# A change to a kernel

A Trainium2 kernel in Tile for eight cores. Each change is traced through the code before it is run; then its result is given, and at the end why.

## The inputs

From the reference program:

~~~python
kernel_name = 'mk_xattn_ffn_d1_seqx_r4_b6be1d'
~~~

The reference program's inputs, by name, type and shape, before any split over the cores:

~~~text
x: bfloat16 [8, 512, 256]
ctx_1024: bfloat16 [8, 64, 256]
L0_xattn_Wq: bfloat16 [256, 16, 64]
L0_xattn_bq: bfloat16 [16, 64]
L0_xattn_Wk: bfloat16 [256, 16, 64]
L0_xattn_bk: bfloat16 [16, 64]
L0_xattn_Wv: bfloat16 [256, 16, 64]
L0_xattn_bv: bfloat16 [16, 64]
L0_xattn_Wo: bfloat16 [16, 64, 256]
L0_xattn_bo: bfloat16 [256]
L0_ffn_wq: bfloat16 [256, 256]
L0_ffn_wk: bfloat16 [256, 256]
L0_ffn_wv: bfloat16 [256, 256]
L0_ffn_wo: bfloat16 [256, 256]
L0_ffn_w1: bfloat16 [256, 1024]
L0_ffn_w2: bfloat16 [1024, 256]
L0_ffn_w3: bfloat16 [256, 1024]
L0_ffn_attn_norm_w: bfloat16 [256]
L0_ffn_ff_norm_w: bfloat16 [256]
L0_ffn_moe_norm_w: bfloat16 [256]
L0_ffn_router_w: bfloat16 [256, 8]
L0_ffn_ew1: bfloat16 [8, 256, 256]
L0_ffn_ew2: bfloat16 [8, 256, 256]
L0_ffn_ew3: bfloat16 [8, 256, 256]
~~~

## The kernel

This version passes the check below.

~~~python
from concourse import mybir
F32 = mybir.dt.float32
BF = mybir.dt.bfloat16
AF = mybir.ActivationFunctionType
ALU = mybir.AluOpType
AX = mybir.AxisListType
EPS = 1e-5
def input_shard_spec():
    b = ("core_a", "core_b", "hbm")
    return {"x": (b, None, None), "ctx_1024": (b, None, None)}
def kernel(tc, ins, outs):
    nc = tc.nc
    with nc.allow_low_precision(reason="bf16 operands, fp32 accumulation"):
        with tc.manual_schedule(), tc.sbuf_pool(name="sb", bufs=1) as sb, tc.sbuf_pool(name="wk", bufs=2) as wk, tc.psum_pool(
            name="ps", bufs=1
        ) as ps, tc.tile_pool(name="dr", bufs=1, space=_dram()) as dr:
            _body(tc, nc, ins, outs, sb, wk, ps, dr)
def _dram():
    from concourse import bass
    return bass.MemoryType.DRAM
def _body(tc, nc, ins, outs, sb, wk, ps, dr):
    mm = nc.tensor.matmul
    v = nc.vector
    act = nc.scalar.activation
    gp = nc.gpsimd
    out = outs[0]
    def W(n):
        return ins["L0_" + n]
    made = {}
    def T(shape, dt, name, **k):
        if name not in made:
            made[name] = sb.tile(shape, dt, name=name, **k)
        return made[name]
    def PS(shape=(128, 512), dt=F32):
        return ps.tile(list(shape), dt, name="psb", tag="B", bufs=8)
    dma = nc.sync.dma_start
    x = T([128, 4, 256], BF, "x")
    ctx = T([64, 256], BF, "ctx")
    b24 = T([24, 128], BF, "b24")
    wqx = T([128, 2, 1024], BF, "wqx", tag="s1")
    wkx = T([128, 2, 1024], BF, "wkx", tag="s0")
    wvx = T([128, 2, 1024], BF, "wvx", tag="s2")
    wox = T([128, 8, 256], BF, "wox", tag="s4")
    bob = T([128, 256], BF, "bob")
    dma(out=x[:], in_=ins["x"][:].rearrange("o (a p) d -> p (o a) d", p=128))
    dma(out=ctx[:], in_=ins["ctx_1024"][0])
    for i, n in enumerate(("bq", "bk", "bv")):
        dma(out=b24[8 * i : 8 * i + 8, :], in_=W("xattn_" + n)[:].rearrange("(j t) e -> j (t e)", t=2))
    for t, n in ((wqx, "Wq"), (wkx, "Wk"), (wvx, "Wv")):
        dma(out=t[:], in_=W("xattn_" + n)[:].rearrange("(k p) h e -> p k (h e)", p=128))
    dma(out=wox[:], in_=W("xattn_Wo")[:].rearrange("h e m -> (h e) m").rearrange("(j p) m -> p j m", p=128))
    dma(out=bob[:], in_=W("xattn_bo")[:].partition_broadcast(128))
    def ldw(name, n, k, m):
        t = T([128, k, m], BF, n)
        dma(out=t[:], in_=W(name)[:].rearrange("(k p) m -> p k m", p=128))
        return t
    wq = ldw("ffn_wq", "wq", 2, 256)
    wkk = ldw("ffn_wk", "wkk", 2, 256)
    wv = ldw("ffn_wv", "wv", 2, 256)
    rw = ldw("ffn_router_w", "rw", 2, 8)
    wo = ldw("ffn_wo", "wo", 2, 256)
    ew1 = T([128, 16, 256], BF, "ew1")
    ew3 = T([128, 16, 256], BF, "ew3")
    ew2 = T([128, 16, 256], BF, "ew2")
    nw = T([128, 3, 256], BF, "nw")
    for hh in range(2):
        for t, n in ((ew1, "ffn_ew1"), (ew3, "ffn_ew3")):
            dma(out=t[:, 8 * hh : 8 * hh + 8, :], in_=W(n)[4 * hh : 4 * hh + 4].rearrange("e (k p) m -> p (e k) m", p=128))
    for i, n in enumerate(("attn_norm_w", "ff_norm_w", "moe_norm_w")):
        dma(out=nw[:, i, :], in_=W("ffn_" + n)[:].partition_broadcast(128))
    w1 = ldw("ffn_w1", "w1", 2, 1024)
    w3 = ldw("ffn_w3", "w3", 2, 1024)
    w2 = ldw("ffn_w2", "w2", 8, 256)
    dma(out=ew2[:], in_=W("ffn_ew2")[:].rearrange("e (k p) m -> p (e k) m", p=128))
    u32 = mybir.dt.uint32
    nhalf = T([128, 4], F32, "nhalf")
    v.memset(nhalf[:], -0.5)
    warm = T([128, 1], F32, "warm")
    act(warm[:], nhalf[:, 0:1], AF.Exp)
    ident = T([128, 128], BF, "ident")
    gp.memset(ident[:], 0.0)
    gp.affine_select(out=ident[:], in_=ident[:], compare_op=ALU.not_equal, fill=1.0, base=0,
                     pattern=[[-1, 128]], channel_multiplier=1)
    KBD = T([128, 8, 128], BF, "KBD")
    VBD = T([128, 8, 128], BF, "VBD")
    v.memset(KBD[:].rearrange("p a b -> p (a b)").bitcast(u32), 0)
    v.memset(VBD[:].rearrange("p a b -> p (a b)").bitcast(u32), 0)
    E2 = T([128, 2], BF, "E2")
    v.memset(E2[:], 0.0)
    v.memset(E2[0:64, 0:1], 1.0)
    v.memset(E2[64:128, 1:2], 1.0)
    VA = T([128, 4, 16, 17], BF, "VA")
    v.memset(VA[:, :, :, 16:17], 1.0)
    st = T([128, 4, 6], F32, "st")
    mv = T([128, 4, 2], F32, "mv")
    rs1 = T([128, 4], F32, "rs1")
    for a in range(4):
        v.bn_stats(st[:, a, :], x[:, a, :])
    for a in range(4):
        v.bn_aggr(mv[:, a, :], st[:, a, :])
        if a % 2:
            c = slice(a - 1, a + 1)
            v.tensor_scalar_add(rs1[:, c], mv[:, c, 1], EPS)
            gp.tensor_tensor(rs1[:, c], rs1[:, c], nhalf[:, 0:2], ALU.pow)
    SEL = T([16, 8, 128], BF, "SEL")
    gp.memset(SEL[:], 0.0)
    selv = SEL[:].rearrange("h j (a b) -> h (j a) b", a=2)
    gp.affine_select(out=selv, in_=selv, compare_op=ALU.not_equal, fill=1.0, base=0, pattern=[[-1, 16], [0, 64]], channel_multiplier=1)
    pc = PS((128, 2, 64), BF)
    for k in range(2):
        nc.tensor.transpose(pc[:, k, :], ctx[:, k * 128 : k * 128 + 128], ident[:64, :64])
    ctxT = T([128, 2, 64], BF, "ctxT")
    nc.scalar.copy(ctxT[:], pc[:])
    pb = PS((128, 24), BF)
    nc.tensor.transpose(pb[:], b24[:], ident[:24, :24])
    bT = T([128, 24], BF, "bT")
    nc.scalar.copy(bT[:], pb[:])
    wqT = T([128, 8, 256], BF, "wqT", tag="s3")
    for half in range(2):
        pw = PS((128, 4, 256), BF)
        for jj in range(4):
            j = half * 4 + jj
            for k in range(2):
                nc.tensor.transpose(pw[:, jj, k * 128 : k * 128 + 128], wqx[:, k, j * 128 : j * 128 + 128], ident[:])
        nc.scalar.copy(wqT[:, half * 4 : half * 4 + 4, :], pw[:])
    def kv_mm(wt):
        pk = PS((128, 8, 64))
        for j in range(8):
            for k in range(2):
                mm(pk[:, j, :], lhsT=wt[:, k, j * 128 : j * 128 + 128], rhs=ctxT[:, k, :], start=(k == 0), stop=(k == 1))
        return pk
    def kv_ev(pk, bcol, BD):
        for hh in range(2):
            s = slice(64 * hh, 64 * hh + 64)
            v.tensor_tensor(BD[s, :, 64 * hh : 64 * hh + 64], pk[s], bT[s, bcol : bcol + 8].unsqueeze(2).to_broadcast([64, 8, 64]), ALU.add)
    xn1 = T([128, 4, 256], BF, "xn1", tag="s5")
    xn1T = T([128, 2, 512], BF, "xn1T")
    def xn1_half(hf):
        for a in (2 * hf, 2 * hf + 1):
            v.tensor_scalar(xn1[:, a, :], x[:, a, :], mv[:, a, 0:1], rs1[:, a : a + 1], ALU.subtract, ALU.mult)
        pt = PS((128, 2, 256), BF)
        for k in range(2):
            for aa in range(2):
                nc.tensor.transpose(pt[:, k, aa * 128 : aa * 128 + 128], xn1[:, 2 * hf + aa, k * 128 : k * 128 + 128], ident[:])
        v.tensor_copy(xn1T[:, :, hf * 256 : hf * 256 + 256], pt[:])
    xn1_half(0)
    pk = kv_mm(wkx)
    kv_ev(pk, 8, KBD)
    xn1_half(1)
    M = T([128, 2, 1024], BF, "M")
    for half in range(2):
        for k in range(2):
            pm = PS()
            for jj in range(4):
                j = half * 4 + jj
                mm(pm[:, jj * 128 : jj * 128 + 128], lhsT=wqT[:, j, k * 128 : k * 128 + 128], rhs=KBD[:, j, :], start=True, stop=True)
            if k == 0:
                nc.scalar.copy(M[:, k, half * 512 : half * 512 + 512], pm[:])
            else:
                v.tensor_copy(M[:, k, half * 512 : half * 512 + 512], pm[:])
    pbs = PS((128, 8))
    for j in range(8):
        mm(pbs[:, j : j + 1], lhsT=KBD[:, j, :], rhs=bT[:, j : j + 1], start=True, stop=True)
    bsc = T([128, 8], F32, "bsc")
    v.tensor_scalar_mul(bsc[:], pbs[:], 0.125)
    xb = T([128, 4, 256], F32, "xb")
    for a in range(4):
        gp.tensor_tensor(xb[:, a, :], x[:, a, :], bob[:], ALU.add)
    P8k = T([128, 4096], BF, "P8k")
    P1 = P8k[:].rearrange("p (a b c) -> p a b c", a=2, b=8)
    N = T([128, 8, 256], BF, "N")
    pss = [None, None]
    shift = {}
    def xs_pair(hf, jp):
        sc = PS((128, 2, 256))
        for t in range(2):
            j = 2 * jp + t
            for k in range(2):
                mm(sc[:, t, :], lhsT=M[:, k, j * 128 : j * 128 + 128], rhs=xn1T[:, k, hf * 256 : hf * 256 + 256], start=(k == 0), stop=(k == 1 and not shift))
            if shift:
                mm(sc[:, t, :], lhsT=SEL[:, j, :], rhs=shift["x"][:, hf * 256 : hf * 256 + 256], start=False, stop=True)
        for t in range(2):
            j = 2 * jp + t
            act(P1[:, hf, j, :], sc[:, t, :], AF.Exp, bias=bsc[:, j : j + 1], scale=0.125)
    def xs_sum(hf, jp):
        if pss[hf] is None:
            pss[hf] = PS((128, 2, 16))
        for t in range(2):
            j = 2 * jp + t
            for aa in range(2):
                mm(pss[hf][:, aa, 2 * j : 2 * j + 2], lhsT=P1[:, hf, j, aa * 128 : aa * 128 + 128], rhs=E2[:], start=True, stop=True)
    def n_mm(jj):
        pn = PS((128, 2, 256))
        for t in range(2):
            mm(pn[:, t, :], lhsT=VBD[:, 2 * jj + t, :], rhs=wox[:, 2 * jj + t, :], start=True, stop=True)
        nc.scalar.copy(N[:, 2 * jj : 2 * jj + 2, :], pn[:])
    rall = T([128, 8, 16], F32, "rall")
    r1 = rall[:, 0:4, :]
    r1b = T([128, 4, 16], BF, "r1b")
    rT = T([16, 512], BF, "rT")
    def xr(hf):
        c = slice(2 * hf, 2 * hf + 2)
        v.reciprocal(r1[:, c], pss[hf][:])
        v.tensor_copy(r1b[:, c], r1[:, c])
        prt = PS((16, 256), BF)
        for aa in range(2):
            nc.tensor.transpose(prt[:, aa * 128 : aa * 128 + 128], r1b[:, 2 * hf + aa, :], ident[:])
        v.tensor_copy(rT[:, hf * 256 : hf * 256 + 256], prt[:])
    def xnorm(hf, jp):
        pbx = PS((128, 2, 256))
        for t in range(2):
            mm(pbx[:, t, :], lhsT=SEL[:, 2 * jp + t, :], rhs=rT[:, hf * 256 : hf * 256 + 256], start=True, stop=True)
        v.tensor_tensor(P1[:, hf, 2 * jp : 2 * jp + 2, :], P1[:, hf, 2 * jp : 2 * jp + 2, :], pbx[:], ALU.mult)
    x2 = T([128, 4, 256], F32, "x2")
    xn2 = T([128, 4, 256], BF, "xn2")
    R = T([128, 4, 256], F32, "R")
    xn2T = T([128, 2, 512], BF, "xn2T")
    st2 = T([128, 4, 6], F32, "st2")
    mv2 = T([128, 4, 2], F32, "mv2")
    rs2 = T([128, 4], F32, "rs2")
    Q = T([128, 2, 512], BF, "Q")
    KE = T([128, 2, 512], BF, "KE")
    KO = T([128, 2, 512], BF, "KO")
    KK = (KE, KO)
    lgs = T([128, 4, 8], F32, "lgs")
    def xout(a):
        hf, aa = a // 2, a % 2
        po = PS((128, 256))
        for j in range(8):
            mm(po[:], lhsT=P1[:, hf, j, aa * 128 : aa * 128 + 128], rhs=N[:, j, :], start=(j == 0), stop=(j == 7))
        v.tensor_tensor(x2[:, a, :], po[:], xb[:, a, :], ALU.add)
        v.bn_stats(st2[:, a, :], x2[:, a, :])
        v.bn_aggr(mv2[:, a, :], st2[:, a, :])
        if aa:
            c = slice(a - 1, a + 1)
            v.tensor_scalar_add(rs2[:, c], mv2[:, c, 1], EPS)
            gp.tensor_tensor(rs2[:, c], rs2[:, c], nhalf[:, 0:2], ALU.pow)
    def ln2(a):
        v.tensor_scalar(xn2[:, a, :], x2[:, a, :], mv2[:, a, 0:1], rs2[:, a : a + 1], ALU.subtract, ALU.mult)
    def ln2t(a):
        pt = PS((128, 2, 128), BF)
        for k in range(2):
            nc.tensor.transpose(pt[:, k, :], xn2[:, a, k * 128 : k * 128 + 128], ident[:])
        nc.scalar.copy(xn2T[:, :, a * 128 : a * 128 + 128], pt[:])
    def qkv(a):
        ts = slice(a * 128, a * 128 + 128)
        pq = PS((128, 4, 128))
        for i, wt in enumerate((wq, wkk)):
            for g in range(2):
                for k in range(2):
                    mm(pq[:, 2 * i + g, :], lhsT=wt[:, k, g * 128 : g * 128 + 128], rhs=xn2T[:, k, ts], start=(k == 0), stop=(k == 1))
        pv = PS((128, 264))
        for k in range(2):
            mm(pv[:, 0:256], lhsT=xn2T[:, k, ts], rhs=wv[:, k, :], start=(k == 0), stop=(k == 1))
        for k in range(2):
            mm(pv[:, 256:264], lhsT=xn2T[:, k, ts], rhs=rw[:, k, :], start=(k == 0), stop=(k == 1))
        nc.scalar.copy(Q[:, :, ts], pq[:, 0:2, :])
        v.tensor_scalar_mul(KO[:, :, ts], pq[:, 2:4, :], mEO[:, 1:2])
        act(KE[:, :, ts], pq[:, 2:4, :], AF.Copy, scale=mEO[:, 0:1])
        v.tensor_copy(VA[:, a, :, 0:16], pv[:, 0:256].rearrange("p (h e) -> p h e", h=16))
        v.tensor_copy(lgs[:, a, :], pv[:, 256:264])
    mEO = T([128, 2], F32, "mEO")
    idv = ident[:].rearrange("p (a c b) -> p c a b", c=2, b=16)
    for c in range(2):
        v.tensor_reduce(mEO[:, c : c + 1], idv[:, c], AX.XY, ALU.add)
    def v_prep():
        kv_ev(kv_mm(wvx), 16, VBD)
    def phase_x(first):
        pss[:] = [None, None]
        for jp in range(4):
            xs_pair(0, jp)
            if jp:
                xs_sum(0, jp - 1)
        xs_pair(1, 0)
        xs_sum(0, 3)
        if first:
            v_prep()
        xs_pair(1, 1)
        xs_sum(1, 0)
        xr(0)
        xs_pair(1, 2)
        xs_sum(1, 1)
        xs_pair(1, 3)
        xs_sum(1, 2)
        xnorm(0, 0)
        if first:
            n_mm(0)
        xnorm(0, 1)
        if first:
            n_mm(1)
        xnorm(0, 2)
        xs_sum(1, 3)
        xnorm(0, 3)
        if first:
            n_mm(2)
            n_mm(3)
        xr(1)
        xout(0)
        xnorm(1, 0)
        xnorm(1, 1)
        xout(1)
        xnorm(1, 2)
        xnorm(1, 3)
        ln2(0)
        ln2(1)
        xout(2)
        ln2t(0)
        ln2t(1)
        xout(3)
        qkv(0)
        ln2(2)
        ln2(3)
        qkv(1)
        ln2t(2)
        ln2t(3)
        for a in range(4):
            gp.tensor_tensor(R[:, a, :], x2[:, a, :], xn2[:, a, :], ALU.add)
    due = {}
    now = [0]
    def later(n, fn):
        due.setdefault(now[0] + n, []).append(fn)
    def tick():
        now[0] += 1
        for fn in due.pop(now[0], []):
            fn()
    h = T([128, 4, 256], BF, "h", tag="s5")
    hT = T([128, 2, 512], BF, "hT")
    junk = T([128, 256], BF, "junk", bufs=2)
    G = T([128, 16, 512], BF, "G")
    y = T([128, 4, 256], BF, "y")
    exps = [0]
    P2 = {}
    def rms(p, wi, tag, done):
        ss = wk.tile([128, 1], F32, name="ss" + tag)
        act(junk[:], p, AF.Square, accum_out=ss[:])
        rr = wk.tile([128, 1], F32, name="rr" + tag)
        t = wk.tile([128, 256], BF, name="t" + tag)
        def one():
            v.tensor_scalar(rr[:], ss[:], 1.0 / 256, EPS, ALU.mult, ALU.add)
            gp.tensor_tensor(rr[:], rr[:], nhalf[:, 0:1], ALU.pow)
        def two():
            v.scalar_tensor_tensor(t[:], p, rr[:], nw[:, wi, :], ALU.mult, ALU.mult)
            done(t)
        later(1, one)
        later(2, two)
    def t_S(a, kt, ip):
        ts = slice(a * 128, a * 128 + 128)
        if a not in P2:
            P2[a] = P8k[:].rearrange("p (a b c) -> p a b c", a=4, b=2) if a == 1 else T([128, 4, a + 1, 512], BF, f"P2_{a}", **({"tag": "s4"} if a == 0 else {}))
        chs = [PS((128, 4, 128)) for _ in range(2)]
        for c in range(4):
            g, par = c // 2, c % 2
            for q in range(2):
                i = ip * 2 + q
                qs = slice(32 * i, 32 * i + 32)
                mm(chs[q][:, c, :], lhsT=KK[par][qs, g, kt * 128 : kt * 128 + 128], rhs=Q[qs, g, ts], start=True, stop=not shift,
                   tile_position=(32 * i, 0))
        if shift:
            for c in range(4):
                for q in range(2):
                    hd = 8 * (c // 2) + 2 * (ip * 2 + q) + c % 2
                    mm(chs[q][:, c, :], lhsT=ident[0:16, hd : hd + 1].to_broadcast([16, 128]), rhs=shift["a"][:, ts], start=False, stop=True)
        for q in range(2):
            i = ip * 2 + q
            act(P2[a][:, i, kt, :], chs[q][:].rearrange("p a b -> p (a b)"), AF.Exp, scale=0.25)
            exps[0] += 1
            if kt == a:
                pv_ = P2[a][:, i, kt, :].rearrange("p (a b) -> p a b", a=4)
                gp.affine_select(out=pv_, in_=pv_, compare_op=ALU.is_ge, fill=0.0, base=0,
                                 pattern=[[0, 4], [1, 128]], channel_multiplier=-1)
    on_ = {}
    def t_AV(a):
        po = PS((128, 16, 17))
        for hd in range(16):
            g, i, par = hd // 8, (hd % 8) // 2, hd % 2
            for kt in range(a + 1):
                mm(po[:, hd, :], lhsT=P2[a][:, i, kt, (2 * g + par) * 128 : (2 * g + par) * 128 + 128], rhs=VA[:, kt, hd, :],
                   start=(kt == 0), stop=(kt == a))
        rc = rall[:, 4 + a, :]
        v.reciprocal(rc, po[:, :, 16])
        on = wk.tile([128, 16, 16], BF, name="on")
        v.tensor_tensor(on[:], po[:, :, 0:16], rc.unsqueeze(2).to_broadcast([128, 16, 16]), ALU.mult)
        on_[a] = on
    def t_T1(a):
        pt = PS((128, 2, 128), BF)
        for k in range(2):
            nc.tensor.transpose(pt[:, k, :], on_[a][:].rearrange("p a b -> p (a b)")[:, k * 128 : k * 128 + 128], ident[:])
        onT = wk.tile([128, 2, 128], BF, name="onT")
        v.tensor_copy(onT[:], pt[:])
        on_[a] = onT
    def t_WO(a):
        pa = PS((128, 256))
        for k in range(2):
            mm(pa[:], lhsT=on_[a][:, k, :], rhs=wo[:, k, :], start=(k == 0), stop=(k == 1))
        def done(t):
            v.tensor_tensor(h[:, a, :], xn2[:, a, :], t[:], ALU.add)
            gp.tensor_tensor(R[:, a, :], R[:, a, :], t[:], ALU.add)
        rms(pa[:], 0, "a", done)
    def t_HT(a):
        pt = PS((128, 2, 128), BF)
        for k in range(2):
            nc.tensor.transpose(pt[:, k, :], h[:, a, k * 128 : k * 128 + 128], ident[:])
        v.tensor_copy(hT[:, :, a * 128 : a * 128 + 128], pt[:])
    wB = T([128, 8, 512], BF, "wB")
    def router():
        m8 = T([128, 4, 8], F32, "m8")
        for a in range(4):
            v.max(m8[:, a, :], lgs[:, a, :])
        le = T([128, 4, 8], F32, "le")
        v.tensor_tensor(le[:], lgs[:], m8[:, :, 0:1].to_broadcast([128, 4, 8]), ALU.subtract)
        ex = T([128, 4, 8], F32, "ex")
        act(ex[:], le[:], AF.Exp)
        sm = T([128, 4], F32, "sm")
        mk = T([128, 4, 8], F32, "mk")
        v.tensor_tensor(mk[:], lgs[:], m8[:, :, 1:2].to_broadcast([128, 4, 8]), ALU.is_ge)
        v.tensor_reduce(sm[:], ex[:], AX.X, ALU.add)
        rsm = T([128, 4], F32, "rsm")
        v.reciprocal(rsm[:], sm[:])
        v.tensor_tensor(mk[:], mk[:], ex[:], ALU.mult)
        gw = T([128, 4, 8], BF, "gw")
        v.tensor_tensor(gw[:], mk[:], rsm[:].unsqueeze(2).to_broadcast([128, 4, 8]), ALU.mult)
        def rest():
            pg = PS((8, 512), BF)
            for a in range(4):
                nc.tensor.transpose(pg[:, a * 128 : a * 128 + 128], gw[:, a, :], ident[:])
            gT = T([8, 512], BF, "gT")
            v.tensor_copy(gT[:], pg[:])
            gd = made.setdefault("gd", None) or dr.tile([8, 512], BF, name="gd")
            made["gd"] = gd
            dma(out=gd[:], in_=gT[:])
            dma(out=wB[:].rearrange("p e t -> p (e t)"), in_=gd[:].rearrange("e t -> (e t)").partition_broadcast(128))
        later(2, rest)
    pend = []
    def t_MA(e, m, silu):
        ph1 = PS()
        ph3 = PS()
        for w_, p_ in ((ew1, ph1), (ew3, ph3)):
            for k in range(2):
                mm(p_[:], lhsT=w_[:, 2 * e + k, m * 128 : m * 128 + 128], rhs=xn2T[:, k, :], start=(k == 0), stop=(k == 1))
        g0 = wk.tile([128, 512], BF, name="g0", bufs=3)
        if silu:
            th = wk.tile([128, 512], BF, name="sl")
            act(th[:], ph1[:], AF.Silu)
        else:
            th = wk.tile([128, 512], F32, name="th")
            act(th[:], ph1[:], AF.Tanh, scale=0.5)
        def two():
            if silu:
                v.tensor_tensor(g0[:], th[:], ph3[:], ALU.mult)
            else:
                u = wk.tile([128, 512], F32, name="u")
                v.scalar_tensor_tensor(u[:], th[:], 1.0, ph1[:], ALU.add, ALU.mult)
                v.scalar_tensor_tensor(g0[:], u[:], 0.5, ph3[:], ALU.mult, ALU.mult)
            gp.tensor_tensor(G[:, 2 * e + m, :], g0[:], wB[:, e, :], ALU.mult)
        later(1, two)
    def t_MB(a, part, st={}):
        if part == 0:
            st[a] = PS((128, 256))
        pm = st[a]
        for i in range(8 * part, 8 * part + 8):
            mm(pm[:], lhsT=G[:, i, a * 128 : a * 128 + 128], rhs=ew2[:, i, :], start=(i == 0), stop=(i == 15))
        if part:
            rms(pm[:], 2, "m", lambda t: gp.tensor_tensor(R[:, a, :], R[:, a, :], t[:], ALU.add))
    G2 = {}
    def t_F1(a, q):
        ts = slice(a * 128, a * 128 + 128)
        if q == 0:
            G2[a] = T([128, 8, 128], BF, f"G2_{a % 3}")
        p1 = PS((128, 4, 128))
        p3 = PS((128, 4, 128))
        for w_, p_ in ((w1, p1), (w3, p3)):
            for c in range(4):
                m = q * 4 + c
                for k in range(2):
                    mm(p_[:, c, :], lhsT=w_[:, k, m * 128 : m * 128 + 128], rhs=hT[:, k, ts], start=(k == 0), stop=(k == 1))
        sl = wk.tile([128, 4, 128], BF, name="sl")
        act(sl[:], p1[:], AF.Silu)
        later(1, lambda: v.tensor_tensor(G2[a][:, q * 4 : q * 4 + 4, :], sl[:], p3[:], ALU.mult))
    def t_F2(a):
        pf = PS((128, 256))
        for m in range(8):
            mm(pf[:], lhsT=G2[a][:, m, :], rhs=w2[:, m, :], start=(m == 0), stop=(m == 7))
        def done(t):
            v.tensor_tensor(y[:, a, :], R[:, a, :], t[:], ALU.add)
            later(1, lambda: send(a))
        rms(pf[:], 1, "f", done)
    every = [T([128, 8, 256], BF, f"every{a}", tag=f"s{a}") for a in range(4)]
    flag = T([1, 1], mybir.dt.int32, "flag")
    ones1 = T([128, 1], BF, "ones1")
    gp.memset(ones1[:], 1.0)
    def range_check():
        ra = rall[:].rearrange("p a b -> p (a b)")
        ok = T([128, 128], BF, "ok")
        v.tensor_scalar(ok[:], ra, 1e-18, None, ALU.is_ge)
        v.scalar_tensor_tensor(ok[:], ra, 1e18, ok[:], ALU.is_le, ALU.mult)
        pc = PS((1, 128))
        mm(pc[:], lhsT=ones1[:], rhs=ok[:], start=True, stop=True)
        fs = T([1, 1], F32, "fs")
        v.tensor_reduce(fs[:], pc[:], AX.X, ALU.add)
        v.tensor_copy(flag[:], fs[:])
    def neg_max_T(mx, dst):
        mb_ = T([128, 4, 16], BF, "mxb")
        v.tensor_scalar_mul(mb_[:], mx[:], -1.0)
        pt = PS((16, 512), BF)
        for a in range(4):
            nc.tensor.transpose(pt[:, a * 128 : a * 128 + 128], mb_[:, a, :], ident[:])
        v.tensor_copy(dst[:], pt[:])
    def true_max_x():
        mx = T([128, 4, 16], F32, "mx")
        shift["x"] = T([16, 512], BF, "nmx")
        onef = T([1, 128], F32, "onef")
        v.memset(onef[:], 1.0)
        brow = T([1, 512], F32, "brow")
        for hh in range(2):
            pb = PS((1, 512))
            for jj in range(4):
                j = 4 * hh + jj
                mm(pb[:, jj * 128 : jj * 128 + 128], lhsT=bT[:, j : j + 1], rhs=KBD[:, j, :], start=True, stop=True)
            v.tensor_copy(brow[:], pb[:])
            for a in range(4):
                p = PS((128, 8, 64))
                pf = p[:].rearrange("p a b -> p (a b)")
                for k in range(2):
                    mm(pf, lhsT=xn1T[:, k, a * 128 : a * 128 + 128], rhs=M[:, k, hh * 512 : hh * 512 + 512], start=(k == 0), stop=False)
                mm(pf, lhsT=onef[:], rhs=brow[:], start=False, stop=True)
                v.tensor_reduce(mx[:, a, 8 * hh : 8 * hh + 8], p[:], AX.X, ALU.max)
        neg_max_T(mx, shift["x"])
    def true_max_a():
        qkv(2)
        qkv(3)
        mx = T([128, 4, 16], F32, "mx")
        shift["a"] = T([16, 512], BF, "nma")
        for a in range(4):
            n = 128 * (a + 1)
            for hd in range(16):
                g, i, par = hd // 8, (hd % 8) // 2, hd % 2
                qs = slice(32 * i, 32 * i + 32)
                p = PS((128, 512))
                mm(p[:, 0:n], lhsT=Q[qs, g, a * 128 : a * 128 + 128], rhs=KK[par][qs, g, 0:n], start=True, stop=True, tile_position=(32 * i, 0))
                u = wk.tile([128, 512], F32, name="u")
                v.tensor_copy(u[:, 0:n], p[:, 0:n])
                d = u[:, n - 128 : n]
                gp.affine_select(out=d, in_=d, compare_op=ALU.is_ge, fill=-3e38, base=0, pattern=[[-1, 128]], channel_multiplier=1)
                v.tensor_reduce(mx[:, a, hd : hd + 1], u[:, 0:n], AX.X, ALU.max)
        neg_max_T(mx, shift["a"])
    NT = 10
    units = [(e, m) for e in range(8) for m in range(2)]
    S = [(a, kt, ip) for a in range(4) for kt in [a] + list(range(a)) for ip in range(2)]
    seq = []
    nm = 0
    last = {}
    for i, s in enumerate(S):
        seq.append((t_S, *s))
        last[s[0]] = len(seq) - 1
        if i == 1:
            seq.append((qkv, 2))
        if i == 3:
            seq.append((qkv, 3))
            seq.append((router,))
        if i >= 4:
            while nm < NT and nm < (i - 3) * NT / (len(S) - 4):
                seq.append((t_MA, *units[nm], False))
                nm += 1
    ins_at = {}
    for a in range(3):
        p = last[a]
        for off, t in ((3, t_AV), (5, t_T1), (7, t_WO), (11, t_HT)):
            ins_at.setdefault(p + off, []).append((t, a))
    out_seq = []
    for i, t in enumerate(seq):
        out_seq.append(t)
        out_seq += ins_at.pop(i, [])
    for k in sorted(ins_at):
        out_seq += ins_at[k]
    f = lambda a, q: (t_F1, a, q)
    mu = [(t_MA, *u, True) for u in units[NT:]]
    tail = [f(0, 0), f(0, 1), (t_AV, 3), mu.pop(0), (t_T1, 3), mu.pop(0), (t_WO, 3), (t_F2, 0) if 0 else mu.pop(0), f(1, 0), f(1, 1)]
    tail += mu + [(t_HT, 3), f(2, 0), (t_MB, 0, 0), (t_MB, 0, 1)]
    tail2 = [(t_F2, 0), f(2, 1), (t_MB, 1, 0), (t_MB, 1, 1), (t_F2, 1), f(3, 0),
                  (t_MB, 2, 0), (t_MB, 2, 1), f(3, 1), (t_F2, 2), (t_MB, 3, 0), (t_MB, 3, 1), (t_F2, 3)]
    with tc.collective(replica_groups=[list(range(8))], shared_outs=[e[:] for e in every], sems=4) as cc:
        def send(a):
            cc.remote_dma_broadcast_einops(every[a][:], y[:, a, :], remote_sem=cc.sems[a], repeat="R p f -> S p R f")
            cc.wait_inc(cc.sems[a], 16, acquire=[every[a][:]])
            dma(out=out[:].rearrange("r (a p) d -> p a r d", p=128)[:, a], in_=every[a][:])
        def run(tasks):
            for t in tasks:
                tick()
                t[0](*t[1:])
            while due:
                tick()
        phase_x(True)
        i = tail.index((t_AV, 3)) + 1
        run(out_seq + tail[:i] + [(range_check,)] + tail[i:])
        good = nc.values_load(flag[0:1, 0:1], min_val=0, max_val=128 * 128)
        with tc.If(good < 128 * 128):
            true_max_x()
            phase_x(False)
            true_max_a()
            run(out_seq + tail)
        run(tail2)
~~~

## The check

Each version is built for the chip and then run in the instruction-level simulator with its race detector on. The run must end, and the outputs must be finite and agree with the reference within bounds. A version can fail by a data race, a semaphore race, a deadlock, NaN or inf, wrong values, a read of memory that it has not written, or a refusal by the build. The simulator fills memory that was never written with NaN and refuses most reads of bytes that still belong to an earlier tile. Tile gives a tile its slot at its first write; tiles of one tag take their slots in the order in which the code first writes them, while other ready work may be reordered; a deadlock over slots is found when the kernel is built. The race detector takes semaphore waits and drains, with what follows from them, as order. Queue order serves between TensorE's matmuls and transposes, except in the row-tile case below; on another engine it does not order a compute instruction's write after an earlier compute instruction's read, whatever the distance. It also counts as data races, when nothing orders them, two engines on one PSUM bank and 32-partition quadrant, reads included; two matmuls from different row tiles of one tiling mode into one bank and quadrant; and two Pool instructions in which different Q7 cores both read or both write the same 16 partitions, the cores being counted from each operand's start partition. A wait on an engine's compute instruction covers its earlier compute instructions. Most reads of SBUF or PSUM bytes last written under another tensor's name are refused, padding included.

## Change 1, to the kernel above

~~~diff
--- before.py
+++ after.py
@@ -355,10 +355,8 @@
                 qs = slice(32 * i, 32 * i + 32)
                 mm(chs[q][:, c, :], lhsT=KK[par][qs, g, kt * 128 : kt * 128 + 128], rhs=Q[qs, g, ts], start=True, stop=not shift,
                    tile_position=(32 * i, 0))
-        if shift:
-            for c in range(4):
-                for q in range(2):
-                    hd = 8 * (c // 2) + 2 * (ip * 2 + q) + c % 2
+                if shift:
+                    hd = 8 * g + 2 * i + par
                     mm(chs[q][:, c, :], lhsT=ident[0:16, hd : hd + 1].to_broadcast([16, 128]), rhs=shift["a"][:, ts], start=False, stop=True)
         for q in range(2):
             i = ip * 2 + q
@@ -592,8 +590,8 @@
         phase_x(True)
         i = tail.index((t_AV, 3)) + 1
         run(out_seq + tail[:i] + [(range_check,)] + tail[i:])
-        good = nc.values_load(flag[0:1, 0:1], min_val=0, max_val=128 * 128)
-        with tc.If(good < 128 * 128):
+        good = nc.values_load(flag[0:1, 0:1], min_val=0, max_val=128 * 128 + 8)
+        with tc.If(good < 128 * 128 + 1):
             true_max_x()
             phase_x(False)
             true_max_a()
~~~

### Trace

1. Hunk one, `t_S`: the separate loop of shift matmuls is removed. Each shift matmul now follows directly after the score matmul for the same `chs[q][:, c, :]`, with `hd = 8 * g + 2 * i + par`. It touches two PSUM tiles of tag "B" (one 2 KiB bank each), `ident`, and `shift["a"]`. Hunk two: `max_val` becomes 16392, and the condition becomes `good < 16385`.

2. When is the block taken? `flag` sums 128 partitions × 128 columns of 0/1 values, at most 16384. So 16384 < 16385 always holds, and 16384 is inside the declared range. `true_max_x`, `phase_x(False)`, `true_max_a` and `run(out_seq + tail)` therefore execute on every run. Before, a good range skipped them.

3. Are the indices the same? For ip=0, c=0, q=0: g=0, i=0, par=0, hd=0 both ways. For ip=0, c=3, q=1: 8+2+1=11 both ways. For ip=1, c=3, q=1: 8+6+1=15 both ways. `t_AV` decodes hd=11 as g=1, i=1, par=1, column 3. The mapping agrees.

4. Does the accumulation hold? `start=True` clears the bits of the whole bank over the written quadrants (the Trainium skill, PSUM page). In the old order, the start for c=3 cleared columns of c=0..2, so their later shift would have overwritten the scores. In the new order, c=0 starts and sets its bits, and its shift adds at once. The start for c=1 then clears bits but keeps c=0's finished data. This arithmetic is now right.

5. Is each bank written from one row tile only? `tile_position=(32 * i, 0)` puts scores on row strip 32i. For ip=0, `chs[0]` uses rows 0 and `chs[1]` rows 32; for ip=1 they are rows 64 and 96. The split into two PSUM tiles keeps the score row tiles apart. The shift matmul has no `tile_position`; its operands `ident[0:16, ...]` and `shift["a"]` start at partition 0 with K=16, which fits strip 0.

6. For ip=0, q=1, c=0, the row-32 matmul writes `chs[1]`, then the row-0 shift writes the same columns. All 128 output partitions are covered, so all four quadrants match. For ip=1 both banks get this pair, rows 64 or 96 against 0. The TensorE page of the Trainium skill ties the row position to where the operands start in SBUF, and a 16-row operand needs only one 32-row strip.

7. Does anything order that pair? Both are TensorE instructions, and queue order does not serve across row tiles. Tile adds no wait for two TensorE writes into one tile from different row tiles. No other engine's instruction stands between them. If the K=16 matmul runs as a full 128-row instruction, the tiling modes differ and the conflict rule for one mode does not apply; the printed code does not set its tile size.

8. The rest of the block: is `true_max_x` sound? For hh=0, `p` receives k=0 with start, k=1, then the `onef` row. The subtracted value is the max in unscaled units, and `SEL` selects head 2j+a, matching `mx` columns. In `xs_pair` each t finishes its shift before the next start, so bits hold. These matmuls all sit at row 0.

9. In `true_max_a`, `qkv(2)` and `qkv(3)` fill Q, KE and KO before all four blocks are read. Each `p` gets one matmul from one row tile. The second tile through a slot waits for the `tensor_copy` reader. Reads cover only `0:n`, which is written.

10. Does repetition corrupt state? `phase_x(False)` rewrites `R`, so earlier additions vanish. `xn1T`, `M`, `N` and `KBD` persist, and `wox` and `xn1` are not read again after their slots pass to `P2_0` and `h`. `due` is empty at the end of each run, and `every` is first written in `tail2`. `mx` and `mxb` are reused under the same names after their readers. These places close.

11. Forecast: values appear right, since step 4 holds. The exposed place is the row-0 shift entering a bank just written from rows 32, 64 or 96, now always executed with nothing ordering it. A PSUM conflict is the likeliest first failure; a full-array K=16 mode would let the version pass.

Verdict before the run: it fails with a data race (chance of passing: 42 in 100).

### Result

The version failed with a data race.

~~~text
concourse.bass_interp.WorkerRaceCondition: Worker process crashed during simulation: 1 (exit code 1), 2 (exit code 1), 3 (exit code 1), 4 (exit code 1), 5 (exit code 1), 6 (exit code 1), 7 (exit code 1), 8 (exit code 1)
Worker 1 raised bass_rust.PsumBankConflict: PSUM bank conflict (core 0): PE WRITE(psb_2443) and the earlier PE WRITE(psb_2443) both use PSUM bank 5, partitions 0-31, and nothing orders them: the earlier instruction is PE instruction #2126 and engine PE is only synchronized with PE instructions through #2120. PSUM collision: two Tensor Engine matmuls from different row tiles (stationary operands at SBUF partitions 32 and 0, tiling mode 32x128) write the same PSUM bank quadrant (partitions 0-127 and 0-127) without ordering. The PE array runs different row tiles of one tiling mode concurrently; o [cut]
Prior Instruction I-2446 :  PE Matmult out=[dt.float32@psb_2443_set:[[512, 128], [1, 128]]] in=[dt.bfloat16@Q_312_set+32768:[[1024, 32], [1, 128]], dt.bfloat16@KE_313_set+32768:[[1024, 32], [1, 128]]] start_tensor_calc=True stop_tensor_calc=False tile_size=(32, 128) tile_position=(32, 0) ldweights=False  layer=timed_kernel
Current Instruction I-2447 :  PE Matmult out=[dt.float32@psb_2443_set:[[512, 128], [1, 128]]] in=[dt.bfloat16@nma_1922_set:[[512, 16], [1, 128]], dt.bfloat16@ident_157_set+2:[[128, 16], [0, 128]]] start_tensor_calc=False stop_tensor_calc=True tile_size=(32, 128) tile_position=(0, 0) ldweights=False  layer=timed_kernel
Prior Instruction Traceback:
File "kernel.py", line 17, in kernel
_body(tc, nc, ins, outs, sb, wk, ps, dr)
File "kernel.py", line 598, in _body
run(out_seq + tail)
File "kernel.py", line 587, in run
t[0](*t[1:])
File "kernel.py", line 356, in t_S
~~~

## Trying a fix

Steps 6 and 7 found it: I-2446 writes psb_2443, bank 5, from row 32, and I-2447, the shift, from row 0, both in mode 32x128. The repair must leave that mode; a 128-row shift does so, as in `xs_pair`, where both modes share a bank.

~~~diff
--- before.py
+++ after.py
@@ -358,5 +358,5 @@
                 if shift:
                     hd = 8 * g + 2 * i + par
-                    mm(chs[q][:, c, :], lhsT=ident[0:16, hd : hd + 1].to_broadcast([16, 128]), rhs=shift["a"][:, ts], start=False, stop=True)
+                    mm(chs[q][:, c, :], lhsT=ident[:, hd : hd + 1].to_broadcast([128, 128]), rhs=shift["a"][:, ts], start=False, stop=True)
         for q in range(2):
             i = ip * 2 + q
@@ -503,5 +503,5 @@
         for a in range(4):
             nc.tensor.transpose(pt[:, a * 128 : a * 128 + 128], mb_[:, a, :], ident[:])
-        v.tensor_copy(dst[:], pt[:])
+        v.tensor_copy(dst[0:16, :], pt[:])
     def true_max_x():
         mx = T([128, 4, 16], F32, "mx")
@@ -528,5 +528,6 @@
         qkv(3)
         mx = T([128, 4, 16], F32, "mx")
-        shift["a"] = T([16, 512], BF, "nma")
+        shift["a"] = T([128, 512], BF, "nma")
+        v.memset(shift["a"][:], 0.0)
         for a in range(4):
             n = 128 * (a + 1)
~~~

A 128-row shift spans the array, so it is no other row tile of the scores' mode. Column `hd` of `ident` selects row `hd` alone; rows 16 to 127 of `nma` are zero, so the sum is unchanged. A partition's bytes stay 1024. The risk is that 32-row scores at rows 32 to 96 beside a 128-row matmul are still reported, or that the repeated run hides a later fault; both weigh less than the closed pair. Chance of passing: 77 in 100.

The patched version passed the check.

The pass confirms that the detector accepts 32-row scores and a 128-row shift in one bank; the patched version was not run on a chip. The patch cures the fault and keeps both hunks, but gives up the shift's 32-row tile. "The repair must leave that mode" is too strong: a shift on the scores' own row strip, or a wait, also orders the pair.

## Why change 1 failed

Row tiles of one tiling mode run concurrently, so queue order does not separate their writes to one bank and quadrant; the message and the PSUM page of the Trainium skill say so. Likely only the untaken `tc.If` protected the old shift loop, which mixed row strips as well. The fault is real on trn2: the page gives error 1004 at four or more fp32 columns, and these matmuls write 128.

The trace in hindsight. The forecast was right, and steps 2, 5, 6 and 7 decided it. The doubt in step 7, "the printed code does not set its tile size", and its echo in step 11 are settled by the tile size that the message prints for both instructions: the conflict rule applies. The pairs at rows 64 and 96 in step 6 are not what the message reports. The failure did not test the accumulation argument of step 4; the patched version keeps the same interleaved order, and its values were within bounds.

To carry over. When a change interleaves matmuls into one PSUM bank, or makes a dormant branch run, compare the row tile and tiling mode of every writer to each bank: where two writers of one tiling mode share a bank and quadrant and their operands start at different SBUF row strips, they need ordering, separate banks or quadrants where they do not accumulate together, the same row strip with the same `tile_position`, or another tiling mode for one of them, such as a full 128-row matmul with zeros in the unused rows.
